# A change to a kernel

A Trainium2 kernel in raw Bass. Each change is traced through the code before it is run; then its result is given, and at the end why.

## The inputs

From the reference program:

~~~python
kernel_name = 'mk_decoder_preln_d1_seqx_r8_f31f26'
~~~

The reference program's inputs, by name, type and shape:

~~~text
x: float32 [16, 128, 128]
ctx_512: float32 [16, 128, 64]
L0_attn_A_log: float32 [128, 16]
L0_attn_D_param: float32 [128]
L0_attn_Wd: float32 [128, 128]
L0_attn_bd: float32 [128]
L0_attn_WB: float32 [128, 16]
L0_attn_bB: float32 [16]
L0_attn_WC: float32 [128, 16]
L0_attn_bC: float32 [16]
L0_attn_Wr: float32 [128, 4]
L0_attn_br: float32 [4]
L0_attn_up_w: float32 [4, 128, 512]
L0_attn_up_b: float32 [4, 512]
L0_attn_down_w: float32 [4, 512, 128]
L0_attn_down_b: float32 [4, 128]
L0_attn_ln_w: float32 [128]
L0_attn_ln_b: float32 [128]
L0_xattn_Wq: float32 [128, 128]
L0_xattn_bq: float32 [128]
L0_xattn_Wk: float32 [64, 128]
L0_xattn_bk: float32 [128]
L0_xattn_Wv: float32 [64, 128]
L0_xattn_bv: float32 [128]
L0_ffn_wg: float32 [128, 8]
L0_ffn_fc1_w: float32 [8, 512, 128]
L0_ffn_fc1_b: float32 [8, 512]
L0_ffn_fc2_w: float32 [8, 512, 128]
L0_ffn_fc2_b: float32 [8, 128]
L0_ffn_ln_gamma: float32 [128]
L0_ffn_ln_beta: float32 [128]
~~~

## The kernel

This version passes the check below. Parts that the changes do not touch are left out, as marked.

~~~python
from contextlib import ExitStack
import concourse.bass as bass
from concourse import mybir
ALU = mybir.AluOpType
ACT = mybir.ActivationFunctionType
AX = mybir.AxisListType
F32 = mybir.dt.float32
BF16 = mybir.dt.bfloat16
U32 = mybir.dt.uint32
I32 = mybir.dt.int32
P = 128
TILES = 16
GT = 4
G = TILES // GT
GW = GT * P
TOKENS = TILES * P
NS = 16
UNITS = G * NS
# ... lines 19 to 24 left out
CAP = 2 * int(1.25 * ((TOKENS + E2 - 1) // E2))
CT = CAP // P
SLOTS = E2 * CAP
HALF = CAP // 2
QN = SLOTS // GW
# ... lines 30 to 40 left out
def pre_at(k, step):
    g, r = divmod(k - PRE0 - step, NS)
    return g if r == 0 and 0 <= g < G else None
def mix_at(k, step):
    g, r = divmod(k - NS - 1 - step, NS)
    return g if r == 0 and 0 <= g < G else None
def kv_at(k, step):
    g, r = divmod(k - NS - 9 - step, NS)
    return g if r == 0 and 0 <= g < G else None
def att_at(k, step):
    g, r = divmod(k - NS - 22 - step, NS)
    return g if r == 0 and 0 <= g < G else None
FIRST_SLOT = PRE0
LAST_SLOT = NS * G + 22 + 21
def decoder_layer(nc, x, ctx, A_log, D_param, Wd, bd, WB, bB, WC, bC, Wr, br, up_w, up_b, down_w,
                  down_b, ln_w, ln_b, Wq, bq, Wk, bk, Wv, bv, wg, fc1_w, fc1_b, fc2_w, fc2_b,
                  ln_gamma, ln_beta, out):
    with ExitStack() as st:
        def sb(name, shape, dt=F32):
            return st.enter_context(nc.sbuf_tensor(name, shape, dt))
        def sem(name):
            return st.enter_context(nc.semaphore(name))
        x_tok = sb("x_tok", [P, TILES, P])
# ... lines 64 to 69 left out
        acc = sb("acc", [P, TILES, P])
# ... lines 71 to 84 left out
        hid2 = sb("hid2", [P, 2, FT, CAP])
# ... lines 86 to 94 left out
        xeT = w2[:].rearrange("p e t d -> p (e t d)")[:, 0:2 * CAP].rearrange("p (b n) -> p b n", b=2)
# ... lines 96 to 99 left out
        token = sb("token", [P, TILES], I32)
        pos = sb("pos", [P, 2, TILES])
        posu = sb("posu", [P, 2, TILES], U32)
# ... lines 103 to 105 left out
        slots_in = nc.dram_tensor("slots_in", [SLOTS, ROW], F32)
# ... lines 107 to 113 left out
        tri = sb("tri", [P, P], BF16)
        ones_bf = sb("ones_bf", [P, P], BF16)
        ones_row = sb("ones_row", [1, P])
        selid = sb("selid", [3 * NROW, NROW], BF16)
        iota8 = sb("iota8", [P, 8])
        nhalf = sb("nhalf", [P, GT])
        vecs = sb("vecs", [NVEC, P])
        cols = sb("cols", [P, NVEC])
        Alog_sb = sb("Alog_sb", [P, NS])
        A_sb = sb("A_sb", [P, NS + 1])
        wd_sb = sb("wd_sb", [P, P])
        wbc_sb = sb("wbc_sb", [P, 2 * NS])
        wr_sb = sb("wr_sb", [P, E1])
        wq_sb = sb("wq_sb", [P, P])
        wk_sb = sb("wk_sb", [CTXD, P])
        wv_sb = sb("wv_sb", [CTXD, P])
        wg_sb = sb("wg_sb", [P, E2])
        bbc_b = sb("bbc_b", [P, 2 * NS])
        br_b = sb("br_b", [P, E1])
        bv_row = sb("bv_row", [1, P])
        bias1 = sb("bias1", [8, P])
        gT = sb("gT", [8, GW])
        affine = sb("affine", [P, 4, P])
        stats = sb("stats", [P, TILES, 6])
        mv = sb("mv", [P, TILES, 2])
        vpe = sb("vpe", [P, TILES])
        rstd = sb("rstd", [P, TILES])
# ... lines 141 to 147 stand in the diff
        ixf = sb("ixf", [P, 2, TILES, 8])
        dif = sb("dif", [P, 2, TILES, 10])
        ex = sb("ex", [P, 2, TILES, 10])
        zs = sb("zs", [P, 2, TILES])
        rz = sb("rz", [P, 2, TILES])
        gate = sb("gate", [P, TILES, 8])
        g2 = sb("g2", [P, TILES, 2])
        den = sb("den", [P, TILES])
        oh = sb("oh", [P, 2, TILES, 8])
        oh_bf = sb("oh_bf", [P, 2, TILES, 8], BF16)
        off = sb("off", [P, TILES + 1, 2, 8])
# ... lines 159 to 164 stand in the diff
        bank = [st.enter_context(nc.psum_tensor(f"bank{i}", [P, GW], F32)) for i in range(8)]
        B_BANK, C_BANK, MIX_BANK, DOWN_BANK, PRE_BANK, ATT_BANK = 0, 1, 2, 5, 6, 7
        UP_BANKS = (3, 4)
        ld_x = [sem(f"ld_x{g}") for g in range(G)]
        ld_vec, ld_w, ld_w2, ld_ctx = sem("ld_vec"), sem("ld_w"), sem("ld_w2"), sem("ld_ctx")
        ld_moe1, ld_fc, ld_fb = sem("ld_moe1"), sem("ld_fc"), sem("ld_fb")
        dve_done = sem("dve_done")
        slow_done = sem("slow_done")
# ... lines 173 to 180 stand in the diff
        z_ps, bc_ps, sp_exp, sp_ln = sem("z_ps"), sem("bc_ps"), sem("sp_exp"), sem("sp_ln")
        rows_ps, rows_done = sem("rows_ps"), sem("rows_done")
        bmax_ps, absx_done, amax_done = sem("bmax_ps"), sem("absx_done"), sem("amax_done")
        worst_ps = sem("worst_ps")
        a_done, B_ps, C_ps, y_started, summed = sem("a_done"), sem("B_ps"), sem("C_ps"), sem("y_started"), sem("summed")
        fcT_ps, fcT_done = sem("fcT_ps"), sem("fcT_done")
        ctxT_ps, ctxT_done = sem("ctxT_ps"), sem("ctxT_done")
        k_ps, k_done, v_ps, v_done = sem("k_ps"), sem("k_done"), sem("v_ps"), sem("v_done")
        lg_ps = [sem(f"lg_ps{k}") for k in range(2)]
        ex_done = [sem(f"ex_done{k}") for k in range(2)]
        gT_ps, gT_done, init_ps, init_done = sem("gT_ps"), sem("gT_done"), sem("init_ps"), sem("init_done")
# ... lines 192 to 198 stand in the diff
        y_sent = [sem(f"y_sent{k}") for k in range(2)]
        ld_y = [sem(f"ld_y{g}") for g in range(G)]
        stored = sem("stored")
        block = st.enter_context(nc.Block())
        N_W, N_W2, N_VEC, N_MOE1, N_FC = 6, 11, 6, 3, 2
        N_CONST = 14
        at = {}
        def grp(t, g):
            return t[:, g * GW:(g + 1) * GW]
        def gsl(g):
            return slice(g * GT, (g + 1) * GT)
        def tiles3(t):
            return t.rearrange("p (j n) -> p j n", n=P)
        @block.vector
        def _(v):
            n = [0]
            def do(ins):
                ins.then_inc(dve_done, 1)
                n[0] += 1
                return n[0]
            def link(ins):
                v.wait_ge(dve_done, do(ins))
            def ln_stats(src, g, k):
                for j in range(GT):
                    do(v.bn_stats(stats[:, g * GT + j, :], src[:, g * GT + j, :]))
                v.wait_ge(dve_done, n[0])
                for j in range(GT):
                    do(v.bn_aggr(mv[:, g * GT + j, :], stats[:, g * GT + j, :]))
                v.wait_ge(dve_done, n[0])
                do(v.tensor_scalar_add(vpe[:, gsl(g)], mv[:, gsl(g), 1], EPS))
                at["vpe", k, g] = n[0]
            def ln_apply(dst, src, g, k):
                v.wait_ge(rstd_done[k], g + 1)
                v.wait_ge(dve_done, at["vpe", k, g])
                for j in range(GT):
                    i = g * GT + j
# ... lines 235 to 240 stand in the diff
                link(v.tensor_reduce(A_sb[:, NS:NS + 1], A_sb[:, 0:NS], AX.X, ALU.max))
                at["A"] = n[0]
                v.wait_ge(const_done, N_CONST)
                v.wait_ge(cols_done, 1)
            def positive_part(g):
                v.wait_ge(z_ps, g + 1)
                v.wait_ge(sp_exp, 2 * g + 1)
                do(v.tensor_scalar(grp(delta, g), bank[MIX_BANK][:], cols[:, C_BD:C_BD + 1], 0.0,
                                   ALU.add, ALU.max))
                at["z", g] = n[0]
            def split_rows(g):
                v.wait_ge(bc_ps, g + 1)
                v.wait_ge(ld_w, 16 * N_W)
                if g:
                    v.wait_ge(rows_ps, g)
                link(v.tensor_tensor(bcm[:, :, 0:2 * NS],
                                     bank[PRE_BANK][:, 0:GT * 2 * NS].rearrange("p (j s) -> p j s", j=GT),
                                     bbc_b[:].unsqueeze(1).to_broadcast([P, GT, 2 * NS]), ALU.add))
                at["bc", g] = n[0]
                link(v.tensor_reduce(bcm[:, :, 2 * NS], bcm[:, :, 0:NS], AX.X, ALU.max,
                                     apply_absolute_value=True))
                link(v.tensor_copy(parts[:, :, 0:NROW], bcm[:]))
                link(v.tensor_tensor(rem[:], bcm[:], parts[:, :, 0:NROW], ALU.subtract))
                link(v.tensor_copy(parts[:, :, NROW:2 * NROW], rem[:]))
                link(v.tensor_tensor(bcm[:], rem[:], parts[:, :, NROW:2 * NROW], ALU.subtract))
                link(v.tensor_copy(parts[:, :, 2 * NROW:3 * NROW], bcm[:]))
                at["parts", g] = n[0]
            def add_log(g):
                v.wait_ge(sp_ln, g + 1)
                v.wait_ge(dve_done, at["z", g])
                do(v.tensor_tensor(grp(delta, g), grp(delta, g), z1[:], ALU.add))
                at["delta", g] = n[0]
            def bound_drive(g):
# ... lines 274 to 277 left out
                link(v.tensor_tensor(z2[:], grp(delta, g), bank[PRE_BANK][:], ALU.mult))
                at["bmax", g] = n[0]
                do(v.tensor_reduce(bound[:, g:g + 1], z2[:], AX.X, ALU.max))
                at["boundmax", g] = n[0]
            def bound_state(g):
# ... lines 283 to 285 left out
                link(v.tensor_tensor_scan(hb[:], am[:].rearrange("p j n -> p (j n)"), z2[:], 0.0,
                                          ALU.mult, ALU.add))
                at["hbound", g] = n[0]
                link(v.tensor_reduce(hmax[:, g:g + 1], hb[:], AX.X, ALU.max))
# ... lines 290 to 292 left out
            def decide(g):
                v.wait_ge(worst_ps, g + 1)
                link(v.tensor_reduce(worst[:, g:g + 1], bank[PRE_BANK][0:1, 0:P], AX.X, ALU.max))
                at["worst", g] = n[0]
                link(v.tensor_scalar(flags[:, g:g + 1], worst[:, g:g + 1], CLIP_H * 0.999, None, ALU.is_gt))
            def drive(k):
# ... lines 299 to 303 left out
                do(v.tensor_tensor(bu[:, k % 2, :], grp(u, g), bank[B_BANK][:], ALU.mult))
                at["b", k] = n[0]
            def scan(k, clipped):
# ... lines 307 to 313 left out
                else:
                    ins = v.tensor_tensor_scan(h[:, k % 2, :], a[:, k % A_RING, :, :].rearrange("p j n -> p (j n)"),
                                               bu[:, k % 2, :], 0.0, ALU.mult, ALU.add)
                do(ins)
                at["h", k] = n[0]
            def scan_clipped(k):
# ... lines 320 to 329 left out
                step(v.scalar_tensor_tensor(hk2, grp(xT, g), -1.0, grp(xT, g), ALU.mult, ALU.max))
                step(v.scalar_tensor_tensor(bk2, hk2, CLIP_DB, bk2, ALU.mult, ALU.min))
                step(v.scalar_tensor_tensor(bk2, hk2, -CLIP_DB, bk2, ALU.mult, ALU.max))
                step(v.tensor_scalar(hk[:, :, 0:1], bk_[:, :, 0:1], CLIP_H, -CLIP_H, ALU.min, ALU.max))
                with v.Fori(1, P) as t:
                    now, before = bass.ds(t, 1), bass.ds(t - 1, 1)
                    step(v.tensor_tensor(hk[:, :, now], ak[:, :, now], hk[:, :, before], ALU.mult))
                    step(v.tensor_tensor(hk[:, :, now], hk[:, :, now], bk_[:, :, now], ALU.add))
                    step(v.tensor_scalar(hk[:, :, now], hk[:, :, now], CLIP_H, -CLIP_H, ALU.min, ALU.max))
            def read_out(k):
# ... lines 340 to 343 left out
                do(v.tensor_tensor(hc[:, k % HC_RING, :], h[:, k % 2, :], bank[C_BANK][:], ALU.mult))
                at["hc", k] = n[0]
            def rank(g, k):
                sl = gsl(g)
                v.wait_ge(dve_done, n[0])
                for i in range(g * GT, (g + 1) * GT):
                    do(v.max(mx[:, k, i, :], lg[:, k, i, :]))
                v.wait_ge(dve_done, n[0])
                for i in range(g * GT, (g + 1) * GT):
                    do(v.max_index(ix[:, k, i, :], mx[:, k, i, :], lg[:, k, i, :]))
                top = mx[:, k, sl, 0:1]
                do(v.tensor_tensor(dif[:, k, sl, 0:8], lg[:, k, sl, :], top.to_broadcast([P, GT, 8]), ALU.subtract))
                do(v.tensor_tensor(dif[:, k, sl, 8:10], mx[:, k, sl, 0:2], top.to_broadcast([P, GT, 2]),
                                   ALU.subtract))
                at["dif", k, g] = n[0]
                v.wait_ge(dve_done, n[0])
                do(v.tensor_copy(ixf[:, k, sl, 0:2], ix[:, k, sl, 0:2]))
                at["ixf", k, g] = n[0]
            def one_hot(dst, g, k, r):
                return v.tensor_tensor(dst, ixf[:, k, gsl(g), r:r + 1].to_broadcast([P, GT, 8]),
                                       iota8[:].unsqueeze(1).to_broadcast([P, GT, 8]), ALU.is_equal)
            def route_first(g):
                v.wait_ge(lg_ps[0], g + 1)
                v.wait_ge(ld_w2, 16 * N_W2)
                do(v.tensor_tensor(lg[:, 0, gsl(g), 0:E1],
                                   bank[MIX_BANK][:, 0:GT * E1].rearrange("p (i e) -> p i e", e=E1),
                                   br_b[:].unsqueeze(1).to_broadcast([P, GT, E1]), ALU.add))
                at["lg", 0, g] = n[0]
                rank(g, 0)
            def inverse_sum(g, k):
                sl = gsl(g)
                v.wait_ge(ex_done[k], g + 1)
                v.wait_ge(dve_done, at["ixf", k, g])
                link(v.tensor_reduce(zs[:, k, sl], ex[:, k, sl, 0:8], AX.X, ALU.add))
                link(v.reciprocal(rz[:, k, sl], zs[:, k, sl]))
            def gate_first(g):
                sl = gsl(g)
                inverse_sum(g, 0)
                link(one_hot(gate[:, sl, :], g, 0, 0))
                do(v.tensor_tensor(gate[:, sl, :], gate[:, sl, :],
                                   rz[:, 0, sl].unsqueeze(2).to_broadcast([P, GT, 8]), ALU.mult))
                at["gate", g] = n[0]
            def add_expert(g, e):
                v.wait_ge(dn_ps, (g * E1 + e + 1) * GT)
                v.wait_ge(init_done, g + 1)
                v.wait_ge(dve_done, at["acc", g, e - 1] if e else at["gate", g])
                for j in range(GT):
                    i = g * GT + j
                    do(v.scalar_tensor_tensor(acc[:, i, :], bank[DOWN_BANK][:, j * P:(j + 1) * P],
                                              gate[:, i, e:e + 1], acc[:, i, :], ALU.mult, ALU.add))
                at["acc", g, e] = n[0]
            def row_max(g):
                v.wait_ge(sc_ps, g + 1)
                do(v.tensor_reduce(nmx[:, gsl(g)], tiles3(bank[ATT_BANK][:]), AX.X, ALU.max, negate=True))
                at["nmx", g] = n[0]
            def add_attention(g):
                v.wait_ge(p_done, g + 1)
                link(v.reciprocal(rps[:, gsl(g)], psums[:, gsl(g)]))
                v.wait_ge(o_ps, g + 1)
                for j in range(GT):
                    i = g * GT + j
                    do(v.scalar_tensor_tensor(x_tok[:, i, :], bank[ATT_BANK][:, j * P:(j + 1) * P],
                                              rps[:, i:i + 1], x_tok[:, i, :], ALU.mult, ALU.add))
                at["x2", g] = n[0]
                v.wait_ge(dve_done, n[0])
            def number_tokens(g):
                do(v.tensor_copy(xrow[:, gsl(g), P:P + 1].bitcast(I32), token[:, gsl(g)].unsqueeze(2)))
                at["row", g] = n[0]
            def route_second(g):
                v.wait_ge(lg_ps[1], g + 1)
                do(v.tensor_copy(lg[:, 1, gsl(g), :],
                                 bank[ATT_BANK][:, 0:GT * E2].rearrange("p (i e) -> p i e", e=E2)))
                at["lg", 1, g] = n[0]
                rank(g, 1)
            def gate_second(g):
                sl = gsl(g)
                inverse_sum(g, 1)
                link(v.tensor_tensor(g2[:, sl, :], ex[:, 1, sl, 8:10],
                                     rz[:, 1, sl].unsqueeze(2).to_broadcast([P, GT, 2]), ALU.mult))
                link(v.tensor_tensor(den[:, sl], g2[:, sl, 0], g2[:, sl, 1], ALU.add))
                link(v.tensor_scalar_max(den[:, sl], den[:, sl], GATE_EPS))
                link(v.reciprocal(den[:, sl], den[:, sl]))
                do(v.tensor_tensor(g2[:, sl, :], g2[:, sl, :], den[:, sl].unsqueeze(2).to_broadcast([P, GT, 2]),
                                   ALU.mult))
                for r in range(2):
                    link(one_hot(oh[:, r, sl, :], g, 1, r))
                do(v.tensor_copy(oh_bf[:, :, sl, :], oh[:, :, sl, :]))
                at["oh", g] = n[0]
            def places(g):
                sl = gsl(g)
                v.wait_ge(cum_ps, g + 1)
                cum = bank[ATT_BANK][:, 0:2 * GT * 8].rearrange("p (r i e) -> p r i e", r=2, i=GT)
                tot = bank[ATT_BANK][:, 2 * GT * 8:4 * GT * 8].rearrange("p (r i e) -> p r i e", r=2, i=GT)
                for j in range(GT):
                    i = g * GT + j
                    link(v.tensor_tensor(off[:, i + 1, :, :], off[:, i, :, :], tot[:, :, j, :], ALU.add))
                link(v.tensor_scalar_add(loc[:, :, sl, :], cum, -1.0))
                at["cum", g] = n[0]
# ... lines 442 to 458 stand in the diff
                        add_expert(g, e)
                if (g := pre_at(k, 0)) is not None:
                    v.wait_ge(ld_x[g], 16)
                    ln_stats(x_tok, g, 0)
                if (g := pre_at(k, 1)) is not None:
                    ln_apply(xn, x_tok, g, 0)
                    if g == 0:
                        decays()
                if (g := pre_at(k, 4)) is not None:
# ... lines 468 to 474 stand in the diff
                if (g := pre_at(k, 11)) is not None:
                    bound_state(g)
                if (g := pre_at(k, 13)) is not None:
                    decide(g)
                if (g := mix_at(k, 1)) is not None:
                    route_first(g)
                if (g := mix_at(k, 5)) is not None:
                    gate_first(g)
# ... lines 483 to 494 stand in the diff
                if (g := att_at(k, 13)) is not None:
                    add_attention(g)
                    ln_stats(x_tok, g, 3)
                if (g := att_at(k, 14)) is not None:
                    ln_apply(xn, x_tok, g, 3)
                    number_tokens(g)
                if (g := att_at(k, 17)) is not None:
                    route_second(g)
                if (g := att_at(k, 19)) is not None:
                    gate_second(g)
                if (g := att_at(k, 21)) is not None:
                    places(g)
            def slot(k, clipped=False):
                if 0 <= k + 1 < UNITS and k >= 0:
                    drive(k + 1)
                if 0 <= k < UNITS:
                    scan(k, clipped)
                if 1 <= k <= UNITS:
                    read_out(k - 1)
                around(k)
            link(v.memset(lg[:], LOW))
            link(v.memset(off[:, 0, :, :], 0.0))
            for k in range(FIRST_SLOT, 0):
                slot(k)
            drive(0)
            for g in range(G):
                flag = v.value_load(flags[0:1, g:g + 1], min_val=0, max_val=1)
                before = n[0]
                with v.If(flag == 1):
                    for k in range(NS * g, NS * (g + 1)):
                        slot(k, True)
                n[0] = before
                with v.Else():
                    for k in range(NS * g, NS * (g + 1)):
# ... lines 529 to 538 stand in the diff
                v.wait_ge(ld_xe[e % 2], 16 * (e // 2 + 1))
                link(v.tensor_scalar(second[:], slot_no[:], off[:, TILES, 0, e:e + 1], float(TOKENS),
                                     ALU.is_ge, ALU.mult))
                link(v.tensor_tensor(dest[:, e, :], xe_tok[:, e % 2, :, P].bitcast(I32), second[:], ALU.add))
                at["dest", e] = n[0]
            def take_out(q):
                v.wait_ge(dn2_ps, 4 * (q + 1))
                if q >= 2:
                    v.wait_ge(y_sent[q % 2], 16 * GT * (q // 2))
                for j in range(GT):
                    do(v.tensor_tensor(yslot[:, q % 2, j * P:(j + 1) * P], bank[4 + q % 2][:, j * P:(j + 1) * P],
                                       fb_b[:, (q * GT + j) // CT, :], ALU.add))
                at["yslot", q] = n[0]
            v.wait_ge(ld_fb, 16)
            done = 0
            for e in range(E2 + 2):
                if e < E2:
                    destinations(e)
                while done < QN and GT * (done + 1) <= CT * (e - 1):
                    take_out(done)
                    done += 1
            for g in range(G):
                v.wait_ge(ld_y[g], 32)
                v.wait_ge(acc_done, g + 1)
                for r, src in enumerate((first_y, second_y)):
                    for j in range(GT):
                        i = g * GT + j
                        do(v.scalar_tensor_tensor(acc[:, i, :], src[:, i, :], g2[:, i, r:r + 1],
# ... lines 567 to 581 stand in the diff
            for dst, src in ((wd_sb[:], Wd), (wbc_sb[:, 0:NS], WB), (wbc_sb[:, NS:2 * NS], WC)):
                sp.dma_start(dst, src).then_inc(ld_w, 16)
            sp.dma_start(fc1raw, fc1_w.rearrange("e (t p) d -> p e t d", p=P)).then_inc(ld_fc, 16)
            for g in range(1, G):
                sp.dma_start(x_tok[:, gsl(g), :], x[gsl(g)].rearrange("b t d -> t b d")).then_inc(ld_x[g], 16)
            sp.dma_start(w1[:], up_w.rearrange("e d f -> d e f")).then_inc(ld_moe1, 16)
            sp.dma_start(w2[:], down_w.rearrange("e (t p) d -> p e t d", p=P)).then_inc(ld_moe1, 16)
            sp.wait_ge(const_done, N_CONST)
            sp.dma_start(bias1[0:E1, :], down_b).then_inc(ld_moe1, 16)
            sp.dma_start(ctx_tok[:], ctx.rearrange("b t d -> t b d")).then_inc(ld_ctx, 16)
            sp.dma_start(fc2[:], fc2_w.rearrange("e (t p) d -> p e t d", p=P)).then_inc(ld_fc, 16)
            for q in range(QN):
                sp.dma_start(slots_in[q * GW:(q + 1) * GW, :].rearrange("(p r) d -> p r d", p=P),
                             blank).then_inc(zeroed, 16)
            for q in range(2 * G):
                sp.dma_start(y_rows[q * GW:(q + 1) * GW, :].rearrange("(p r) d -> p r d", p=P),
# ... lines 598 to 604 stand in the diff
                    sp.wait_ge(dve_done, at["dest", e - 2])
                sp.dma_start(xe_tok[:, e % 2, :, :], slots_in[e * CAP:(e + 1) * CAP, :].rearrange(
                    "(j p) d -> p j d", p=P)).then_inc(ld_xe[e % 2], 16)
            for k in range(2):
                sp.wait_ge(y_sent[k], 16 * GT * (QN // 2))
            for g in range(G):
                for r, dst in enumerate((first_y, second_y)):
# ... lines 612 to 618 stand in the diff
        def _(pool):
            made = [0]
            def step(ins):
                ins.then_inc(pool_step, 1)
                made[0] += 1
            def const(ins):
                ins.then_inc(const_done, 1)
            step(pool.memset(ident[:], 0.0))
            step(pool.memset(blank, 0.0))
            step(pool.memset(ident_bf[:], 0.0))
            step(pool.memset(tri[:], 1.0))
            step(pool.memset(selid[:], 0.0))
            const(pool.memset(nhalf[:], -0.5))
            pool.wait_ge(pool_step, made[0])
            for m in (ident, ident_bf):
                const(pool.affine_select(out=m[:], in_=m[:], compare_op=ALU.not_equal, fill=1.0, base=0,
                                         pattern=[[-1, P]], channel_multiplier=1))
            for r in range(3):
                ins = pool.affine_select(out=selid[:], in_=selid[:], compare_op=ALU.not_equal, fill=1.0,
                                         base=-NROW * r, pattern=[[-1, NROW]], channel_multiplier=1)
                if r < 2:
                    step(ins)
                    pool.wait_ge(pool_step, made[0])
                else:
                    const(ins)
            const(pool.memset(am[:], 0.0))
            const(pool.memset(a[:], 0.0))
            const(pool.affine_select(out=tri[:], in_=tri[:], compare_op=ALU.is_ge, fill=0.0, base=0,
                                     pattern=[[1, P]], channel_multiplier=-1))
            const(pool.memset(ones_bf[:], 1.0))
            const(pool.memset(ones_row[:], 1.0))
            const(pool.iota(iota8[:], pattern=[[1, 8]], base=0, channel_multiplier=0,
                            allow_small_or_imprecise_dtypes=True))
            const(pool.iota(slot_no[:], pattern=[[P, CT]], base=0, channel_multiplier=1,
                            allow_small_or_imprecise_dtypes=True))
# ... lines 654 to 666 stand in the diff
                    pool.wait_ge(y_started, g + 1)
                else:
                    pool.wait_ge(summed, k)
                pool.wait_ge(dve_done, at["hc", k])
                pool.tensor_tensor(grp(yD, g), grp(yD, g), hc[:, k % HC_RING, :], ALU.add).then_inc(summed, 1)
            for k in range(FIRST_SLOT, LAST_SLOT + 1):
                if 0 <= k - 1 < UNITS:
# ... lines 674 to 680 stand in the diff
                if (g := pre_at(k, 8)) is not None:
                    pool.wait_ge(dve_done, at["boundmax", g])
                    pool.wait_ge(absx_done, g + 1)
                    pool.tensor_tensor(z2[:], z2[:], absx[:], ALU.mult).then_inc(w_done, 1)
# ... lines 685 to 714 stand in the diff
                    t = q * GT + j
                    pool.wait_ge(dve_done, at["dest", t // CT])
                    pool.indirect_dma_start(
                        y_rows[:], bass.IndirectOffsetOnAxis(ap=dest[:, t // CT, t % CT:t % CT + 1], axis=0),
                        yslot[:, q % 2, j * P:(j + 1) * P], None, bounds_check=2 * TOKENS - 1,
# ... lines 720 to 725 stand in the diff
                return t.rearrange("(o d) -> o d", o=1).broadcast_to([P, k])
            def load(dst, src, done):
                act.dma_start(dst, src).then_inc(done, 16)
            for src, r in ((bd, C_BD), (D_param, C_D), (bq, C_BQ), (bk, C_BK)):
                load(vecs[r:r + 1, :], src.rearrange("(o d) -> o d", o=1), ld_vec)
            load(vecs[C_UPB:C_UPB + E1 * FT, :], up_b.rearrange("e (t p) -> (e t) p", p=P), ld_vec)
            load(vecs[C_FCB:C_FCB + E2 * FT, :], fc1_b.rearrange("e (t p) -> (e t) p", p=P), ld_vec)
            load(Alog_sb[:], A_log, ld_w)
            load(bbc_b[:, 0:NS], everywhere(bB, NS), ld_w)
            load(bbc_b[:, NS:2 * NS], everywhere(bC, NS), ld_w)
            load(wr_sb[:], Wr, ld_w2)
            load(br_b[:], everywhere(br, E1), ld_w2)
            load(wq_sb[:], Wq, ld_w2)
            load(wk_sb[:], Wk, ld_w2)
            load(wv_sb[:], Wv, ld_w2)
            load(bv_row[:], bv.rearrange("(o d) -> o d", o=1), ld_w2)
            load(wg_sb[:], wg, ld_w2)
            for k, t in enumerate((ln_w, ln_b, ln_gamma, ln_beta)):
                load(affine[:, k, :], everywhere(t, P), ld_w2)
            act.wait_ge(ld_w, 16 * N_W)
            act.activation(Alog_sb[:], Alog_sb[:], ACT.Exp).then_inc(A_exp, 1)
            act.wait_ge(cols_ps, 1)
            act.activation(cols[:], bank[ATT_BANK][:, 0:NVEC], ACT.Copy).then_inc(cols_done, 1)
            act.wait_ge(cols_done, 1)
            act.wait_ge(const_done, N_CONST)
            def turn(k, g, b):
                act.wait_ge(xT_ps[k], g + 1)
# ... lines 753 to 761 left out
            def exp_scores(g, k):
                act.wait_ge(dve_done, at["dif", k, g])
                act.activation(ex[:, k, gsl(g), :], dif[:, k, gsl(g), :], ACT.Exp).then_inc(ex_done[k], 1)
# ... lines 765 to 772 left out
            for k in range(FIRST_SLOT, LAST_SLOT + 1):
                if (g := pre_at(k, 4)) is not None:
# ... lines 775 to 782 left out
                if (g := pre_at(k, 8)) is not None:
# ... lines 784 to 788 left out
                if (g := att_at(k, 10)) is not None:
# ... lines 790 to 795 left out
                if (g := att_at(k, 18)) is not None:
                    exp_scores(g, 1)
                if (g := pre_at(k, 4)) is not None:
# ... lines 799 to 802 left out
                if (g := pre_at(k, 7)) is not None:
# ... lines 804 to 806 left out
                if (g := pre_at(k, 2)) is not None:
                    turn(0, g, PRE_BANK)
                if (g := pre_at(k, 3)) is not None:
# ... lines 810 to 814 left out
                if (g := pre_at(k, 5)) is not None:
# ... lines 816 to 820 left out
                if (g := pre_at(k, 6)) is not None:
# ... lines 822 to 830 left out
                if (g := mix_at(k, 7)) is not None:
                    act.wait_ge(init_ps, g + 1)
                    act.activation(acc[:, gsl(g), :], tiles3(bank[MIX_BANK][:]), ACT.Copy).then_inc(init_done, 1)
# ... lines 834 to 840 left out
                if (g := kv_at(k, 4)) is not None:
                    act.wait_ge(v_ps, g + 1)
                    act.activation(v_tok[:, gsl(g), :], tiles3(bank[MIX_BANK][:]), ACT.Copy).then_inc(v_done, 1)
                if (g := att_at(k, 5)) is not None:
                    turn(1, g, ATT_BANK)
                if (g := att_at(k, 6)) is not None:
# ... lines 847 to 849 left out
                if (g := att_at(k, 11)) is not None:
                    act.wait_ge(pT_ps, g + 1)
                    act.activation(grp(xT, g), bank[ATT_BANK][:], ACT.Copy).then_inc(pT_done, 1)
                if (g := att_at(k, 15)) is not None:
# ... lines 854 to 857 left out
            def copy_expert(e):
# ... lines 859 to 862 left out
                act.activation(xeT[:, e % 2, GW:CAP], bank[7][:, 0:CAP - GW], ACT.Copy).then_inc(xeT_done, 1)
# ... lines 864 to 877 left out
        def _(pe):
# ... lines 879 to 887 left out
            def turn_xn(k, g, b):
                o = claim(b, (xT_done[k], g + 1))
                pe.wait_ge(dve_done, at["norm", (0, 2, 3)[k], g])
# ... lines 891 to 901 left out
            def broadcast_row(b, row, g, done):
                pe.wait_ge(rows_done, g + 1)
                pe.matmul(bank[b][:], selid[:, row:row + 1].to_broadcast([3 * NROW, P]), rows[:, g % 2, :],
                          start=True, stop=True).then_inc(done, 1)
# ... lines 906 to 912 left out
            def down(g, e, j):
                m = g * E1 + e
                pe.wait_ge(hid_done, (m + 1) * FT)
                if j == 0 and m:
                    pe.wait_ge(dve_done, at["acc", (m - 1) // E1, (m - 1) % E1])
# ... lines 918 to 921 left out
            def around(k):
                if (g := pre_at(k, 2)) is not None:
                    turn_xn(0, g, PRE_BANK)
                if (g := pre_at(k, 3)) is not None:
# ... lines 926 to 929 left out
                if (g := pre_at(k, 3)) is not None:
# ... lines 931 to 936 left out
                if (g := pre_at(k, 5)) is not None:
# ... lines 938 to 943 left out
                if (g := pre_at(k, 6)) is not None:
                    o = claim(PRE_BANK, (dve_done, at["bmax", g]))
                    pe.matmul(o[:], selid[:, NROW - 1:NROW].to_broadcast([3 * NROW, P]), rows[:, g % 2, :],
                              start=True, stop=True).then_inc(bmax_ps, 1)
                if (g := pre_at(k, 12)) is not None:
# ... lines 949 to 961 left out
            def around_mixture(k):
                if (g := mix_at(k, 0)) is not None:
                    o = claim(MIX_BANK, (dve_done, at["lg", 0, g]))
                    pe.wait_ge(ld_w2, 16 * N_W2)
# ... lines 966 to 997 left out
            def around_attention(k):
# ... lines 999 to 1014 left out
                if (g := att_at(k, 5)) is not None:
                    turn_xn(1, g, ATT_BANK)
                if (g := att_at(k, 6)) is not None:
                    o = claim(ATT_BANK, (q_done, g + 1))
                    pe.matmul(o[:], wq_sb[:], grp(xT, g), start=True, stop=True).then_inc(q_ps, 1)
                if (g := att_at(k, 7)) is not None:
# ... lines 1021 to 1027 left out
                if (g := att_at(k, 11)) is not None:
# ... lines 1029 to 1032 left out
                if (g := att_at(k, 12)) is not None:
# ... lines 1034 to 1040 left out
                if (g := att_at(k, 15)) is not None:
                    turn_xn(2, g, ATT_BANK)
                if (g := att_at(k, 16)) is not None:
# ... lines 1044 to 1049 left out
                if (g := att_at(k, 20)) is not None:
                    o = claim(ATT_BANK, (dve_done, at["cum", g]))
                    pe.wait_ge(dve_done, at["oh", g])
                    nc_ = 2 * GT * 8
                    pe.matmul(o[:, 0:nc_], tri[:], oh_bf[:, :, gsl(g), :], start=True, stop=True)
                    pe.matmul(o[:, nc_:2 * nc_], ones_bf[:], oh_bf[:, :, gsl(g), :], start=True,
# ... lines 1056 to 1131 left out
~~~

## The check

Each version is built for the chip and then run in the instruction-level simulator with its race detector on. The run must end, and the outputs must be finite and agree with the reference within bounds. A version can fail by a data race, a semaphore race, a deadlock, NaN or inf, wrong values, a read of memory that it has not written, or a refusal by the build. The simulator fills memory that was never written with NaN and refuses most reads of bytes that still belong to an earlier tile. The race detector takes semaphore waits and drains, with what follows from them, as order. Queue order serves between TensorE's matmuls and transposes, except in the row-tile case below; on another engine it does not order a compute instruction's write after an earlier compute instruction's read, whatever the distance. It also counts as data races, when nothing orders them, two engines on one PSUM bank and 32-partition quadrant, reads included; two matmuls from different row tiles of one tiling mode into one bank and quadrant; and two Pool instructions in which different Q7 cores both read or both write the same 16 partitions, the cores being counted from each operand's start partition. A wait on an engine's compute instruction covers its earlier compute instructions. Most reads of SBUF or PSUM bytes last written under another tensor's name are refused, padding included.

## Change 1, to the kernel above

~~~diff
--- before.py
+++ after.py
@@ -141,7 +141,10 @@
         bound = sb("bound", [P, G])
         hmax = sb("hmax", [P, G])
         worst = sb("worst", [1, G])
-        flags = sb("flags", [1, G], I32)
+        flags = sb("flags", [1, G + 1], I32)
+        blank_word = sb("blank_word", [1, 1])
+        load = sb("load", [P, 8])
+        overload = sb("overload", [P, 1])
         lg = sb("lg", [P, 2, TILES, 8])
         mx = sb("mx", [P, 2, TILES, 8])
         ix = sb("ix", [P, 2, TILES, 8], U32)
@@ -159,6 +162,8 @@
         loc = sb("loc", [P, 2, TILES, 8])
         locs = sb("locs", [P, 2, TILES])
         keep = sb("keep", [P, 2, TILES])
+        ahead = sb("ahead", [P, TILES, 8])
+        aheads = sb("aheads", [P, TILES])
         nmx = sb("nmx", [P, TILES])
         psums = sb("psums", [P, TILES])
         rps = sb("rps", [P, TILES])
@@ -173,8 +178,8 @@
         const_done, pool_step = sem("const_done"), sem("pool_step")
         rstd_done = [sem(f"rstd_done{k}") for k in range(5)]
         u_done, w_done = sem("u_done"), sem("w_done")
-        affine_step, x1_done, acc_done = sem("affine_step"), sem("x1_done"), sem("acc_done")
-        fin_done = sem("fin_done")
+        xb_done, acc_done, fin_done = sem("xb_done"), sem("acc_done"), sem("fin_done")
+        dispatched = sem("dispatched")
         cols_ps, cols_done, A_exp = sem("cols_ps"), sem("cols_done"), sem("A_exp")
         xT_ps = [sem(f"xT_ps{k}") for k in range(3)]
         xT_done = [sem(f"xT_done{k}") for k in range(3)]
@@ -192,7 +197,7 @@
         up_ps, hid_done, dn_ps = sem("up_ps"), sem("hid_done"), sem("dn_ps")
         q_ps, q_done, sc_ps, p_step, p_done = sem("q_ps"), sem("q_done"), sem("sc_ps"), sem("p_step"), sem("p_done")
         pT_ps, pT_done, o_ps, cum_ps = sem("pT_ps"), sem("pT_done"), sem("o_ps"), sem("cum_ps")
-        zeroed, scattered = sem("zeroed"), sem("scattered")
+        zeroed, scattered, scattered_again = sem("zeroed"), sem("scattered"), sem("scattered_again")
         ld_xe = [sem(f"ld_xe{k}") for k in range(2)]
         xeT_ps, xeT_done = sem("xeT_ps"), sem("xeT_done")
         up2_ps, hid2_done, dn2_ps = sem("up2_ps"), sem("hid2_done"), sem("dn2_ps")
@@ -235,6 +240,19 @@
                     do(v.tensor_scalar(dst[:, i, :], src[:, i, :], mv[:, i, 0:1], rstd[:, i:i + 1],
                                        ALU.subtract, ALU.mult))
                 at["norm", k, g] = n[0]
+            def ln_center(g, w):
+                v.wait_ge(dve_done, n[0])
+                for j in range(GT):
+                    i = g * GT + j
+                    do(v.scalar_tensor_tensor(acc[:, i, :], acc[:, i, :], mv[:, i, 0:1], affine[:, w, :],
+                                              ALU.subtract, ALU.mult))
+            def ln_scale_add(dst, g):
+                v.wait_ge(dve_done, n[0])
+                for j in range(GT):
+                    i = g * GT + j
+                    do(v.scalar_tensor_tensor(dst[:, i, :], acc[:, i, :], rstd[:, i:i + 1], x_tok[:, i, :],
+                                              ALU.mult, ALU.add))
+                v.wait_ge(dve_done, n[0])
             def decays():
                 v.wait_ge(A_exp, 1)
                 link(v.tensor_scalar_mul(A_sb[:, 0:NS], Alog_sb[:], -1.0))
@@ -442,17 +460,31 @@
                 for r in range(2):
                     do(v.tensor_tensor(loc[:, r, sl, :], loc[:, r, sl, :], off[:, sl, r, :], ALU.add))
                 v.wait_ge(dve_done, n[0])
-                choose(sl, 0, GT)
-                at["pos1", g] = n[0]
-            def choose(sl, r, tiles):
-                link(v.tensor_tensor(loc[:, r, sl, :], loc[:, r, sl, :], oh[:, r, sl, :], ALU.mult))
-                link(v.tensor_reduce(locs[:, r, sl], loc[:, r, sl, :], AX.X, ALU.add))
-                do(v.tensor_scalar(keep[:, r, sl], locs[:, r, sl], CAP - 0.5, None, ALU.is_lt))
-                link(v.scalar_tensor_tensor(pos[:, r, sl], ixf[:, 1, sl, r], float(CAP), locs[:, r, sl],
-                                            ALU.mult, ALU.add))
-                link(v.scalar_tensor_tensor(pos[:, r, sl], pos[:, r, sl], -float(SLOTS), keep[:, r, sl],
+                choose(sl)
+                at["pos", g] = n[0]
+            def keep_second(sl, seen):
+                first = off[:, seen:seen + 1, 0, :].to_broadcast([P, sl.stop - sl.start, 8])
+                link(v.tensor_tensor(ahead[:, sl, :], oh[:, 1, sl, :], first, ALU.mult))
+                link(v.tensor_reduce(aheads[:, sl], ahead[:, sl, :], AX.X, ALU.add))
+                link(v.tensor_tensor(aheads[:, sl], aheads[:, sl], locs[:, 1, sl], ALU.add))
+                link(v.tensor_scalar(keep[:, 1, sl], aheads[:, sl], CAP - 0.5, None, ALU.is_lt))
+            def choose(sl):
+                for r in range(2):
+                    do(v.tensor_tensor(loc[:, r, sl, :], loc[:, r, sl, :], oh[:, r, sl, :], ALU.mult))
+                v.wait_ge(dve_done, n[0])
+                for r in range(2):
+                    do(v.tensor_reduce(locs[:, r, sl], loc[:, r, sl, :], AX.X, ALU.add))
+                v.wait_ge(dve_done, n[0])
+                do(v.tensor_scalar(keep[:, 0, sl], locs[:, 0, sl], CAP - 0.5, None, ALU.is_lt))
+                keep_second(sl, sl.stop)
+                do(v.scalar_tensor_tensor(pos[:, 0, sl], ixf[:, 1, sl, 0], float(CAP), locs[:, 0, sl],
+                                          ALU.mult, ALU.add))
+                link(v.scalar_tensor_tensor(pos[:, 1, sl], ixf[:, 1, sl, 1], float(CAP), locs[:, 1, sl],
+                                            ALU.mult, ALU.subtract))
+                link(v.tensor_scalar_add(pos[:, 1, sl], pos[:, 1, sl], float(CAP - 1)))
+                link(v.scalar_tensor_tensor(pos[:, :, sl], pos[:, :, sl], -float(SLOTS), keep[:, :, sl],
                                             ALU.add, ALU.mult))
-                link(v.tensor_scalar_add(posu[:, r, sl], pos[:, r, sl], float(SLOTS)))
+                link(v.tensor_scalar_add(posu[:, :, sl], pos[:, :, sl], float(SLOTS)))
             def around(k):
                 for e in range(E1):
                     if (g := mix_at(k, 4 * e + 8)) is not None:
@@ -468,7 +500,7 @@
                     positive_part(g)
                 if (g := pre_at(k, 4)) is not None:
                     split_rows(g)
-                if (g := pre_at(k, 5)) is not None:
+                if (g := pre_at(k, 6)) is not None:
                     add_log(g)
                 if (g := pre_at(k, 7)) is not None:
                     bound_drive(g)
@@ -483,12 +515,13 @@
                 if (g := att_at(k, 0)) is not None:
                     v.wait_ge(dve_done, at["acc", g, E1 - 1])
                     ln_stats(acc, g, 1)
+                    ln_center(g, 0)
                 if (g := att_at(k, 1)) is not None:
-                    ln_apply(acc, acc, g, 1)
-                if (g := att_at(k, 3)) is not None:
-                    v.wait_ge(x1_done, g + 1)
+                    v.wait_ge(rstd_done[1], g + 1)
+                    v.wait_ge(xb_done, g + 1)
+                    ln_scale_add(x_tok, g)
                     ln_stats(x_tok, g, 2)
-                if (g := att_at(k, 4)) is not None:
+                if (g := att_at(k, 2)) is not None:
                     ln_apply(xn, x_tok, g, 2)
                 if (g := att_at(k, 9)) is not None:
                     row_max(g)
@@ -529,10 +562,11 @@
                         slot(k)
             for k in range(UNITS, LAST_SLOT + 1):
                 slot(k)
-            link(v.tensor_tensor(loc[:, 1, :, :], loc[:, 1, :, :],
-                                 off[:, TILES:TILES + 1, 0, :].to_broadcast([P, TILES, 8]), ALU.add))
-            choose(slice(0, TILES), 1, TILES)
-            at["pos2"] = n[0]
+            link(v.tensor_tensor(load[:], off[:, TILES, 0, :], off[:, TILES, 1, :], ALU.add))
+            link(v.tensor_reduce(overload[:], load[:], AX.X, ALU.max))
+            link(v.tensor_scalar(flags[:, G:G + 1], overload[0:1, :], CAP + 0.5, None, ALU.is_gt))
+            at["overfull"] = n[0]
+            keep_second(slice(0, TILES), TILES)
             for r in range(2):
                 link(v.tensor_tensor(g2[:, :, r], g2[:, :, r], keep[:, r, :], ALU.mult))
             def destinations(e):
@@ -567,15 +601,12 @@
                                                   acc[:, i, :], ALU.mult, ALU.add))
                     v.wait_ge(dve_done, n[0])
                 ln_stats(acc, g, 4)
-            for g in range(G):
-                ln_apply(acc, acc, g, 4)
-                v.wait_ge(dve_done, n[0])
-                for kk in (2, 3):
-                    link(v.tensor_tensor(acc[:, gsl(g), :], acc[:, gsl(g), :],
-                                         affine[:, kk, :].unsqueeze(1).to_broadcast([P, GT, P]),
-                                         ALU.mult if kk == 2 else ALU.add))
-                link(v.tensor_tensor(acc[:, gsl(g), :], acc[:, gsl(g), :], x_tok[:, gsl(g), :], ALU.add))
-                at["out", g] = n[0]
+                ln_center(g, 2)
+                at["centered", g] = n[0]
+            v.wait_ge(xb_done, 2 * G)
+            v.wait_ge(rstd_done[4], G)
+            ln_scale_add(acc, G - 1)
+            at["out"] = n[0]
         @block.sync
         def _(sp):
             sp.dma_start(x_tok[:, gsl(0), :], x[gsl(0)].rearrange("b t d -> t b d")).then_inc(ld_x[0], 16)
@@ -598,7 +629,7 @@
                              blank[:, :, 0:P]).then_inc(zeroed, 16)
             sp.wait_ge(up_ps, G * E1 * FT)
             sp.dma_start(fb_b, fc2_b.rearrange("(o e) d -> o e d", o=1).broadcast_to([P, E2, P])).then_inc(ld_fb, 16)
-            sp.wait_ge(scattered, 16 * 2 * TILES)
+            sp.wait_ge(dispatched, 1)
             for e in range(E2):
                 if e >= 2:
                     sp.wait_ge(xeT_ps, e - 1)
@@ -612,7 +643,10 @@
                     sp.dma_start(dst[:, gsl(g), :], y_rows[r * TOKENS + g * GW:r * TOKENS + (g + 1) * GW, :]
                                  .rearrange("(j p) d -> p j d", p=P)).then_inc(ld_y[g], 16)
             for g in range(G):
-                sp.wait_ge(dve_done, at["out", g])
+                if g < G - 1:
+                    sp.wait_ge(fin_done, 2 * (g + 1))
+                else:
+                    sp.wait_ge(dve_done, at["out"])
                 sp.dma_start(out[gsl(g)].rearrange("b t d -> t b d"), acc[:, gsl(g), :]).then_inc(stored, 16)
             sp.wait_ge(stored, 16 * G)
         @block.gpsimd
@@ -654,13 +688,17 @@
             const(pool.iota(token[:], pattern=[[P, TILES]], base=0, channel_multiplier=1))
             const(pool.memset(bias1[:], 0.0))
             const(pool.memset(blank[:, :, P:P + 1].bitcast(I32), NOWHERE))
+            def add_bias(g, w):
+                pool.tensor_tensor(x_tok[:, gsl(g), :], x_tok[:, gsl(g), :],
+                                   affine[:, w, :].unsqueeze(1).to_broadcast([P, GT, P]), ALU.add
+                                   ).then_inc(xb_done, 1)
             def inverse_root(g, k):
                 pool.wait_ge(dve_done, at["vpe", k, g])
                 pool.tensor_tensor(rstd[:, gsl(g)], vpe[:, gsl(g)], nhalf[:], ALU.pow).then_inc(rstd_done[k], 1)
-            def dispatch(r, i):
+            def dispatch(r, i, done):
                 pool.indirect_dma_start(slots_in[:], bass.IndirectOffsetOnAxis(ap=posu[:, r, i:i + 1], axis=0),
                                         xrow[:, i, :], None, bounds_check=SLOTS - 1,
-                                        oob_is_err=False).then_inc(scattered, 16)
+                                        oob_is_err=False).then_inc(done, 16)
             def add_state(k):
                 g = k // NS
                 if k % NS == 0:
@@ -674,7 +712,11 @@
                     add_state(k - 1)
                 if (g := pre_at(k, 0)) is not None:
                     inverse_root(g, 0)
-                if (g := pre_at(k, 6)) is not None:
+                if (g := pre_at(k, 2)) is not None:
+                    pool.wait_ge(dve_done, at["norm", 0, g])
+                    pool.wait_ge(ld_w2, 16 * N_W2)
+                    add_bias(g, 1)
+                if (g := pre_at(k, 7)) is not None:
                     pool.wait_ge(dve_done, at["delta", g])
                     pool.wait_ge(xT_done[0], g + 1)
                     pool.tensor_tensor(grp(u, g), grp(delta, g), grp(xT, g), ALU.mult).then_inc(u_done, 1)
@@ -685,30 +727,30 @@
                 if (g := att_at(k, 0)) is not None:
                     inverse_root(g, 1)
                 if (g := att_at(k, 1)) is not None:
-                    pool.wait_ge(dve_done, at["norm", 1, g])
-                    for w in range(2):
-                        pool.tensor_tensor(acc[:, gsl(g), :], acc[:, gsl(g), :],
-                                           affine[:, w, :].unsqueeze(1).to_broadcast([P, GT, P]),
-                                           ALU.add if w else ALU.mult).then_inc(affine_step, 1)
-                        pool.wait_ge(affine_step, 2 * g + w + 1)
-                    pool.tensor_tensor(x_tok[:, gsl(g), :], x_tok[:, gsl(g), :], acc[:, gsl(g), :],
-                                       ALU.add).then_inc(x1_done, 1)
-                if (g := att_at(k, 3)) is not None:
                     inverse_root(g, 2)
                 if (g := att_at(k, 13)) is not None:
                     inverse_root(g, 3)
                 if (g := att_at(k, 14)) is not None:
                     pool.wait_ge(dve_done, at["norm", 3, g])
                     pool.tensor_copy(acc[:, gsl(g), :], xn[:, gsl(g), :]).then_inc(acc_done, 1)
+                    add_bias(g, 3)
                 if (g := att_at(k, 21)) is not None:
                     if g == 0:
                         pool.wait_ge(zeroed, 16 * (QN + 2 * G))
-                    pool.wait_ge(dve_done, at["pos1", g])
-                    for j in range(GT):
-                        dispatch(0, g * GT + j)
-            pool.wait_ge(dve_done, at["pos2"])
-            for i in range(TILES):
-                dispatch(1, i)
+                    pool.wait_ge(dve_done, at["pos", g])
+                    if g:
+                        pool.wait_ge(scattered, 16 * 2 * GT * g)
+                    for r in range(2):
+                        for j in range(GT):
+                            dispatch(r, g * GT + j, scattered)
+            pool.wait_ge(scattered, 16 * 2 * TILES)
+            pool.wait_ge(dve_done, at["overfull"])
+            overfull = pool.value_load(flags[0:1, G:G + 1], min_val=0, max_val=1)
+            with pool.If(overfull == 1):
+                for i in range(TILES):
+                    dispatch(0, i, scattered_again)
+                pool.wait_ge(scattered_again, 16 * TILES)
+            pool.memset(blank_word[:], 0.0).then_inc(dispatched, 1)
             for q in range(QN):
                 pool.wait_ge(dve_done, at["yslot", q])
                 for j in range(GT):
@@ -720,6 +762,15 @@
                         oob_is_err=False).then_inc(y_sent[q % 2], 16)
             for g in range(G):
                 inverse_root(g, 4)
+                if g < G - 1:
+                    pool.wait_ge(dve_done, at["centered", g])
+                    pool.wait_ge(rstd_done[4], g + 1)
+                    pool.tensor_tensor(acc[:, gsl(g), :], acc[:, gsl(g), :],
+                                       rstd[:, gsl(g)].unsqueeze(2).to_broadcast([P, GT, P]), ALU.mult
+                                       ).then_inc(fin_done, 1)
+                    pool.wait_ge(fin_done, 2 * g + 1)
+                    pool.tensor_tensor(acc[:, gsl(g), :], acc[:, gsl(g), :], x_tok[:, gsl(g), :], ALU.add
+                                       ).then_inc(fin_done, 1)
         @block.scalar
         def _(act):
             def everywhere(t, k):
~~~

### Trace

1. Hunks in order.
   - `flags` grows to `[1, G+1]`. New: `blank_word`, `load`, `overload`, `ahead`, `aheads`.
   - Semaphores: `affine_step` and `x1_done` go. `xb_done`, `dispatched`, `scattered_again` come.
   - DVE: new `ln_center` and `ln_scale_add`.
   - `choose` handles both ranks per group, and `keep_second` is new.
   - `add_log` moves from pre 5 to pre 6, and the Pool product `u` from pre 6 to pre 7.
   - Attention norm moves to att 0, 1, 2.
   - The end of DVE adds an overload flag. The final norm is split between Pool and DVE.
   - SP waits on `dispatched`, then `fin_done` or `at["out"]`.
   - Pool: `add_bias`, early second dispatch, conditional redispatch, final multiply and add.

2. Bias into `x_tok`. At pre 2 Pool waits `at["norm", 0, g]` and `ld_w2` 176, then adds `affine[:, 1]`. The norm wait follows the DVE reads of `x_tok[g]`, which followed `ld_x[g]`. `N_W2` is 11: seven loads (wr, br, wq, wk, wv, bv, wg) plus four affine rows. The transposes take `xn`, so the printed lines show no reader of the raw `x_tok` before att 1.

3. Can `xb_done >= g+1` be met by the other bias? `decide` at pre 13 must precede slot 16g, so PRE0 is at most -14. The pre 2 slots are then at most -12, 4, 20, 36. The att 14 slots are 52, 68, 84, 100. So increments 1..4 are ln_b for g = 0..3 and 5..8 are ln_beta, all from Pool. DVE at att 1 waits for 1, 2, 3, 4 and gets the right one. The final wait for 2G = 8 covers everything.

4. Attention norm, g=0. `ln_stats(acc, 0, 1)` waits between bn_stats and bn_aggr and before the vpe add. `ln_center` waits `n[0]`, then writes `(acc - mean) * ln_w`. At att 1 DVE waits `rstd_done[1]` 1 and `xb_done` 1, and `ln_scale_add` waits `n[0]` before writing `acc*rstd + x_tok`. The result x + b + LN·w equals the old value. Its closing wait precedes `ln_stats(x_tok, g, 2)`, so `stats` and `mv` are not overwritten under a reader.

5. `rstd` and `vpe` reuse. Pool writes `rstd` for k=2 after `at["vpe", 2, g]`, which is later than the DVE read of rstd k=1. DVE rewrites `vpe` only after waiting on the Pool read through `rstd_done[1]`. For k=4, the k=3 read was waited by `ln_apply`. The removed `x1_done` wait guarded a Pool write of `x_tok`, and DVE itself now does that write.

6. Cycle check at att 0..2. Pool at att 1 waits vpe 2, made by DVE in the same slot. DVE there needs Pool's att 0 root and an old bias. DVE at att 2 needs Pool's att 1 root. Each edge points backwards, so nothing closes a ring.

7. `add_log` at pre 6 sits before `bound_drive` at pre 7, so `z2 = delta * bank` still reads finished delta: add_log's increment precedes, and the waits of `bound_drive` fall in omitted lines. Would its read of delta be ordered if they hold none? Between them other DVE work runs, `drive` and `scan` among it, but for g=0 none. Lines 274 to 277 are left out and precede the link. They already had to order delta in the old code, where only one more slot lay between, so the answer rests on unseen lines. Pool's `u` waits `at["delta", g]` explicitly. Unit 16g is driven in slot 16g-1, while pre 7 is at most 16g-7, so the one-slot shift leaves room. The ACT and PE users of delta are left out.

8. `choose`. The two masked `loc` products are followed by a wait, and the two reductions by another. `keep[:,0]` is a `do`, but the links in `keep_second` wait for later counts and cover it. pos rank 0 is also a `do`, and the rank 1 link covers it before the joint `pos[:, :, sl]` operation. `off[:, seen:seen+1, 0, :]` is `[P,1,8]`, broadcast to `[P,4,8]`, or `[P,16,8]` at the end. Row `sl.stop` was just written with link in `places`. `ahead`, `aheads`, `load`, `overload` are all written before being read.

9. Values. First choices fill slot l0 upwards. Second choices use CAP-1-l1 and are kept early if seen_first + l1 < CAP. Within one group the second slot is at least seen_first, so the eight unordered scatters of a group hit distinct rows. A later group's first choice may hit an earlier second's row. `pool.wait_ge(scattered, 128*g)` orders that: 128, 256, 384, each the full count issued so far. The Trainium skill's DMA page requires exactly the full count.

10. Overfull case. Early keep is a superset of final keep. A second choice finally rejected has CAP-1-l1 < first_total, so its row is a first-choice row, and the redispatch of rank 0 restores it. A finally kept second lies at or above first_total. `destinations` marks `slot_no >= off[TILES,0,e]` as second, which matches. With total exactly CAP there is no overlap, and CAP+0.5 leaves the flag 0. Empty slots carry NOWHERE. `keep_second(slice(0,TILES), TILES)` then gives the true mask for `g2`, with earlier readers of `keep` and `aheads` already waited.

11. Conditional on Pool. Pool waits `scattered` 512, then `at["overfull"]`, set after the linked flag write, then loads `flags[0:1, G:G+1]`, 0 or 1. The branch waits 256 on its own semaphore, a full count. The memset of `blank_word` increments `dispatched`, an engine instruction after those waits, so both paths give SP one increment. The vector code already uses this value_load and If form.

12. Does the ACT helper named `load` collide with the new tensor `load`? It is defined inside the ACT function, so it is local. The vector code sees the tensor.

13. Final norm. `ln_center(g, 2)` uses ln_gamma, and ln_beta is already in `x_tok` from att 14, after norm 3. Pool for g=0..2: waits vpe, `centered`, and `rstd_done[4]` g+1, multiplies, waits `fin_done` 1, 3, 5, adds `x_tok`. SP waits 2, 4, 6. Pool's read of `x_tok` follows its own write: is that ordered? `dispatched` comes after every add_bias, SP loads `xe_tok` after it, DVE reaches yslot after that, and Pool waits on yslot. For g=3 DVE waits `xb_done` 8 and `rstd_done[4]` 4, and SP waits `at["out"]`.

14. Write of `acc` by Pool's copy at att 14: it waits norm 3, later than DVE's read in `ln_scale_add`. Pool operands are all SBUF, starting at partition 0. New space is about 0.7 KB per partition; the total cannot be formed from printed lines.

15. Weighing: no printed line shows a fault. The riskiest new accesses are second-choice scatters that later first choices may overwrite. They are closed by the `scattered` wait per group and the redispatch under the flag. The residual risk is the omitted lines around delta and the space total. The forecast is a pass.

Verdict before the run: it passes the check (chance of passing: 85 in 100).

### Result

The version passed the check.

## Why change 1 passed

A near version failed with a data race:

~~~text
RaceCondition: Single-core race (core 0)
WRITE(slots_in) without proper synchronization with prior op WRITE(slots_in) that updates scattered to 384, but this WRITE only waited on scattered >= 0. Both are SDMA packets (numbered per (queue, engine) ring, over the whole run, in the order their producers registered them): prior is packet #23 on SWDGE queue 0 (qPoolDynamic) engine 8; current is packet #25 on SWDGE queue 0 (qPoolDynamic) engine 8: same ring (engine 8), but no packet from #23 up to (not including) #25 carries DMB or WB, and a bit on the later packet itself orders nothing before it. Remedy: DMB or WB on the earlier packet (o [cut]
[cut]
~~~

From that version to this one (the hunks that bear on the fault; 2 others are left out):

~~~diff
--- before.py
+++ after.py
@@ -461,4 +463,10 @@
                 choose(sl)
                 at["pos", g] = n[0]
+            def keep_second(sl, seen):
+                first = off[:, seen:seen + 1, 0, :].to_broadcast([P, sl.stop - sl.start, 8])
+                link(v.tensor_tensor(ahead[:, sl, :], oh[:, 1, sl, :], first, ALU.mult))
+                link(v.tensor_reduce(aheads[:, sl], ahead[:, sl, :], AX.X, ALU.add))
+                link(v.tensor_tensor(aheads[:, sl], aheads[:, sl], locs[:, 1, sl], ALU.add))
+                link(v.tensor_scalar(keep[:, 1, sl], aheads[:, sl], CAP - 0.5, None, ALU.is_lt))
             def choose(sl):
                 for r in range(2):
@@ -468,5 +476,6 @@
                     do(v.tensor_reduce(locs[:, r, sl], loc[:, r, sl, :], AX.X, ALU.add))
                 v.wait_ge(dve_done, n[0])
-                link(v.tensor_scalar(keep[:, :, sl], locs[:, :, sl], CAP - 0.5, None, ALU.is_lt))
+                do(v.tensor_scalar(keep[:, 0, sl], locs[:, 0, sl], CAP - 0.5, None, ALU.is_lt))
+                keep_second(sl, sl.stop)
                 do(v.scalar_tensor_tensor(pos[:, 0, sl], ixf[:, 1, sl, 0], float(CAP), locs[:, 0, sl],
                                           ALU.mult, ALU.add))
@@ -735,4 +739,6 @@
                         pool.wait_ge(zeroed, 16 * (QN + 2 * G))
                     pool.wait_ge(dve_done, at["pos", g])
+                    if g:
+                        pool.wait_ge(scattered, 16 * 2 * GT * g)
                     for r in range(2):
                         for j in range(GT):
~~~

Second choices take rows downwards from `CAP-1`, first choices upwards, so they can meet in `slots_in`. Two lines keep the writes ordered.

Inside a group, `keep_second(sl, sl.stop)` keeps a second choice only if its count plus all first choices seen so far is below `CAP`. Its row then lies above every first-choice row of that group, so the eight unordered scatters hit different rows. A later group's first choice may still reach such a row. `pool.wait_ge(scattered, 16 * 2 * GT * g)` orders that: 128, 256, 384, each the full count issued so far.

The near version had neither. Its message names a prior write raising `scattered` to 384, the 24th scatter and so the last second choice of group 2, and a current write that waited on `scattered >= 0`. Packet #25 is likely a first choice of group 3. The deciding rule, that two DMAs' writes to the same bytes are not ordered by sharing one ring, so that here the later scatter needs the completion wait, comes from the message and the Trainium skill's DMA page. The `keep_second` lines close pairs inside a group, which this message does not name; either half alone was not run.

A provisional second choice that loses its row loses it to a first choice of a later group, whose scatter is ordered after it by that wait. The rank 0 redispatch, behind `scattered` 512 and the `overfull` flag, then writes the same first-choice rows again.

On a chip. No chip run of this version is shown, and a pass in the simulator leaves that open.

The trace in hindsight. The forecast was right. Step 9 decided it: distinct rows within a group, and full-count waits of 128, 256 and 384 between groups. Step 10 adds that a second choice finally rejected sits on a first-choice row, but its claim that the redispatch restores that row is false, and step 15 repeats it: the later group's first choice has already overwritten the row in order, and the redispatch only repeats that write. Step 14's "about 0.7 KB per partition" is rough: by size alone `ahead` 512, `aheads` 64, `load` 32, `overload` 4, `blank_word` 4 and the extra flag 4 make 620 bytes. Step 7 left the order of delta before `bound_drive` to omitted lines, and step 14 left the space total open; the pass settles both for the build and simulator. Step 2's claim about readers of raw `x_tok` covered printed lines only.

To carry over. When indirect scatters from two ends of a table are issued early from partial counts, check that rows within an unordered batch are distinct and that each later batch waits for the full completion count of the earlier ones.
